# A change to a kernel

A Trainium2 kernel in Tile for eight cores. Each change is traced through the code before it is run; then its result is given, and at the end why.

## The inputs

From the reference program:

~~~python
kernel_name = 'mk_macaron_d1_jaxref_r8_ac37a9'
_drawn_inputs = setup_float32
def setup_float32(seed: int=0):
    np.random.seed(seed)
    _w = jnp.asarray
    def _L0_attn_setup():
        import jax, jax.numpy as jnp
        import numpy as np
        D_MODEL = 128
        NUM_HEADS = 16
        D_K = D_MODEL // NUM_HEADS
        BATCH, SEQ = (2, 256)
        key = jax.random.key(0)
        k = jax.random.split(key, 5)
        std = np.sqrt(2.0 / (D_MODEL + D_MODEL)).astype(np.float32)
        return {'x': jax.random.normal(k[0], (BATCH, SEQ, D_MODEL), dtype=jnp.float32), 'WQ': jax.random.normal(k[1], (D_MODEL, D_MODEL), dtype=jnp.float32) * std, 'WK': jax.random.normal(k[2], (D_MODEL, D_MODEL), dtype=jnp.float32) * std, 'WV': jax.random.normal(k[3], (D_MODEL, D_MODEL), dtype=jnp.float32) * std, 'WO': jax.random.normal(k[4], (D_MODEL, D_MODEL), dtype=jnp.float32) * std}
    _L0_attn_in = _L0_attn_setup()
    def _L0_ffn_setup():
        import jax, jax.numpy as jnp
        import numpy as np
        B, T, D, H, E, TOPK = (2, 256, 128, 256, 8, 2)
        key = jax.random.key(0)
        ks = jax.random.split(key, 5)
        s_in = 1.0 / np.sqrt(D)
        s_hid = 1.0 / np.sqrt(H)
        return {'x': jax.random.normal(ks[0], (B, T, D), dtype=jnp.float32), 'gate_w': jax.random.normal(ks[1], (E, D), dtype=jnp.float32) * s_in, 'w1': jax.random.normal(ks[2], (E, H, D), dtype=jnp.float32) * s_in, 'w2': jax.random.normal(ks[3], (E, D, H), dtype=jnp.float32) * s_hid, 'w3': jax.random.normal(ks[4], (E, H, D), dtype=jnp.float32) * s_in}
    _L0_ffn_in = _L0_ffn_setup()
    _d = {'L0_attn_x': _L0_attn_in['x'], 'L0_attn_WQ': _L0_attn_in['WQ'], 'L0_attn_WK': _L0_attn_in['WK'], 'L0_attn_WV': _L0_attn_in['WV'], 'L0_attn_WO': _L0_attn_in['WO'], 'L0_ffn_gate_w': _L0_ffn_in['gate_w'], 'L0_ffn_w1': _L0_ffn_in['w1'], 'L0_ffn_w2': _L0_ffn_in['w2'], 'L0_ffn_w3': _L0_ffn_in['w3']}
    _x0 = _d['L0_attn_x']
    _d['L0_attn_x'] = jax.random.normal(jax.random.fold_in(jax.random.key(0), 1), (16, 256, 128), dtype=_x0.dtype)
    del _x0
    return _d
def setup_float32(seed=0):
    import zlib
    import numpy as np
    out = dict(_drawn_inputs(seed))
    spreads = {}
    factors = {}
    for name, (base, spread) in spreads.items():
        noise = np.random.default_rng([zlib.crc32(name.encode()), seed]).standard_normal(out[name].shape)
        drawn = base * np.exp(spread * noise) if base else spread * noise
        out[name] = jnp.asarray(drawn.astype(out[name].dtype))
    for name, factor in factors.items():
        out[name] = (out[name] * factor).astype(out[name].dtype)
    return out
def setup_inputs():
    return {k: jnp.asarray(v).astype(jnp.bfloat16) for k, v in setup_float32(0).items()}
~~~

## The kernel

This version passes the check below.

~~~python
import contextlib
import numpy as np
import concourse.bass as bass
import concourse.tile as tile
from concourse import mybir
from concourse.kernels.custom_comms.operand import get_peer_info
from concourse.libnrt import ArmIdentity
BF = mybir.dt.bfloat16
F32 = mybir.dt.float32
I32 = mybir.dt.int32
ALU = mybir.AluOpType
ACT = mybir.ActivationFunctionType
AX = mybir.AxisListType
EPS = 1e-5
E = 8
D = 128
BOUND = 60.0 * np.sqrt(8.0)
ORDER1 = '''
lc j J jv J j gw J jv h7 j h1 jv h5 h2 Jv J h0 h3 jv Jv jv h4 h9 jv g0 j g1 j g3
h8 y0 g2 y1 g4 h6 g5 g6 J y2 y3 J g7 g8 y4 y5 g9 y6 J y7 h11 q0 h10 h13 g11 g10 J J h15 q0v
y8 h12 g13 y9 g15 q0 g12 h14 g14 q0 y10 q0v y11 y12 y13 y14 y15 q1v b0 a a q1v a q0v a q1v b0 a b0 a
q1v a f0 q1 a A A b1 q1 f0 ?0 f0 A f0 A f0 b1 pv A A A b1 f1 p A silu pv w f1 ?1
f1 p
'''
ORDER2 = '''
H0 pv p H6 f1 H2 H3 f1 p H1 H7 P pv G0 p Pv G1 p H4 G2 P H5 G3 p G4 Y0 Pv H8 H10 P
Y1 Y2 Y3 P H15 G5 H9 G7 Y4 G6 P Y5 P H12 G8 P G9 H13 P Y6 G10 Y7 H11 G13 G11 P H14 Y8 G12 Y9
G14 Y10 G15 Y11 Y12 Y13 Y14 Y15
'''
def input_shard_spec():
    return {"L0_attn_x": (("core_a", "core_b", "hbm"), None, None)}
def kernel(tc, ins, outs):
    nc = tc.nc
    x_in, out = ins["L0_attn_x"], outs[0]
    with contextlib.ExitStack() as st:
        P = st.enter_context(tc.sbuf_pool(name="P", bufs=1))
        W = st.enter_context(tc.sbuf_pool(name="W", bufs=2))
        PS = st.enter_context(tc.psum_pool(name="PS", bufs=1))
        def mm(out_, lhsT, rhs, start=True, stop=True, **k):
            nc.tensor.matmul(out_, lhsT, rhs, start=start, stop=stop, skip_group_check=True, **k)
        turn = dict(h=0, m=0, y=0)
        def bank(kind, n, shape, dt, name):
            turn[kind] += 1
            return PS.tile(shape, dt, name=name, tag="%s%d" % (kind, turn[kind] % n), bufs=1)
        def m_tile(shape, dt=F32, name="m"):
            return bank("m", 2, shape, dt, name)
        def h_tile(shape, name="hh", dt=F32):
            return bank("h", 4, shape, dt, name)
        nc.scalar.preload_act_table(ACT.Silu)
        x_bf = P.tile([128, 4, D], BF, name="x_bf")
        for s, q in enumerate((nc.sync, nc.scalar)):
            q.dma_start(
                out=x_bf[:, 2 * s : 2 * s + 2, :], in_=x_in[s, :, :].rearrange("(p t) d -> p t d", t=2)
            )
        gn = P.tile([8, D], BF, name="gn")
        nc.scalar.dma_start(out=gn[:], in_=ins["L0_ffn_gate_w"][:, :])
        w1T = P.tile([128, E, 2, 128], BF, name="w1T")
        w3T = P.tile([128, E, 2, 128], BF, name="w3T")
        w2T = P.tile([128, 2, E, D], BF, name="w2T")
        for w, wT in (("w1", w1T), ("w3", w3T)):
            nc.sync.dma_start_transpose(
                out=wT[:].rearrange("p e c h -> p (e c h)"), in_=ins["L0_ffn_" + w].rearrange("e h d -> (e h) d")
            )
        for c in range(2):
            nc.sync.dma_start_transpose(
                out=w2T[:, c, :, :].rearrange("p e d -> p (e d)"),
                in_=ins["L0_ffn_w2"][:, :, 128 * c : 128 * (c + 1)].rearrange("e d h -> (e d) h"),
            )
        wa = P.tile([128, 4, D], BF, name="wa")
        for i, n in enumerate(("WQ", "WK", "WV", "WO")):
            nc.scalar.dma_start(out=wa[:, i, :], in_=ins["L0_attn_" + n][:, :])
        wz = P.tile([128, 512], BF, name="wz")
        nc.vector.memset(wz[:], 0.0)
        every = P.tile([128, 2, 8, 256], BF, name="every")
        nc.sync.dma_start(
            out=every[:].rearrange("p s r f -> p (s r f)").rearrange("p (a f) -> p a f", f=512),
            in_=wz[:].unsqueeze(1).to_broadcast([128, 8, 512]),
        )
        ones = P.tile([128, 128], BF, name="ones")
        nc.gpsimd.memset(ones[:], 1.0)
        ident = P.tile([128, 128], BF, name="ident")
        nc.gpsimd.affine_select(
            out=ident[:], in_=ones[:], compare_op=ALU.is_equal, fill=0.0, base=0, pattern=[[-1, 128]], channel_multiplier=1
        )
        euler = P.tile([128, 2], F32, name="euler")
        nc.vector.memset(euler[:], float(np.e))
        mhalf = P.tile([128, 2], F32, name="mhalf")
        nc.vector.memset(mhalf[:], -0.5)
        tie = P.tile([1, 2, E], BF, name="tie")
        for e in range(E):
            nc.vector.memset(tie[:, :, e : e + 1], -1e-6 * e)
        cmask = P.tile([128, 128], BF, name="cmask")
        hm16 = P.tile([128, 16], F32, name="hm16")
        ve = P.tile([128, 2, 2, 16, 9], BF, name="ve")
        hm4 = P.tile([128, 4], F32, name="hm4")
        def late_consts():
            for lo, hi, b in ((0, 128, 64), (0, 64, 0), (64, 128, 0)):
                f = 0 if b else 64
                nc.gpsimd.affine_select(
                    out=cmask[lo:hi, f : f + 64], in_=ones[lo:hi, 0:64], compare_op=ALU.is_ge, fill=0.0, base=b,
                    pattern=[[1, 64]], channel_multiplier=-1,
                )
            nc.gpsimd.memset(ve[:], 0.0)
            for t in range(2):
                nc.gpsimd.memset(ve[64 * t : 64 * t + 64, :, t, :, 8:9], 1.0)
            nc.gpsimd.memset(hm16[:], 1.0)
            nc.gpsimd.affine_select(
                out=hm16[:], in_=hm16[:], compare_op=ALU.is_ge, fill=0.0, base=0, pattern=[[-8, 16]],
                channel_multiplier=1,
            )
            nc.gpsimd.affine_select(
                out=hm16[:], in_=hm16[:], compare_op=ALU.is_ge, fill=0.0, base=7, pattern=[[8, 16]],
                channel_multiplier=-1,
            )
            nc.vector.reduce_max(out=hm4[:], in_=hm16[:].rearrange("p (g j) -> p j g", j=4), axis=AX.X)
        gT = P.tile([128, 8], BF, name="gT")
        def vcopy(out_, in_):
            nc.vector.tensor_copy(out=out_, in_=in_)
        on_dve = [False]
        def cp(out_, in_):
            if on_dve[0]:
                nc.vector.tensor_copy(out=out_, in_=in_)
            else:
                nc.scalar.copy(out_, in_)
        def gate_weights():
            gtp = m_tile([128, 8], BF, name="gtp")
            nc.tensor.transpose(gtp[:], gn[:], ident[0:8, 0:8])
            vcopy(gT[:], gtp[:])
        def norm_T(xt, res, tag):
            st6 = W.tile([128, 2, 6], F32, name="st6")
            mv = W.tile([128, 2, 2], F32, name="mv")
            rs = W.tile([128, 2], F32, name="rs")
            ve = W.tile([128, 2], F32, name="ve")
            xn = W.tile([128, 2, D], BF, name="xn" + tag)
            for t in range(2):
                nc.vector.bn_stats(out=st6[:, t, :], in_=xt(t))
            for t in range(2):
                nc.vector.bn_aggr(out=mv[:, t, :], in_=st6[:, t, :])
            nc.vector.tensor_scalar_add(out=ve[:], in0=mv[:, :, 1], scalar1=EPS)
            nc.gpsimd.tensor_tensor(out=rs[:], in0=ve[:], in1=mhalf[:], op=ALU.pow)
            yield
            for t in range(2):
                nc.vector.tensor_scalar(
                    out=xn[:, t, :], in0=xt(t), scalar1=mv[:, t, 0:1], scalar2=rs[:, t : t + 1],
                    op0=ALU.subtract, op1=ALU.mult,
                )
            yield
            pt = m_tile([128, 2, 128], BF, name="ptx")
            for t in range(2):
                nc.tensor.transpose(pt[:, t, :], xn[:, t, :], ident[:])
            xnT = W.tile([128, 256], BF, name="xnT" + tag)
            if tag == "a":
                cp(xnT[:].rearrange("p (q t) -> p t q", t=2), pt[:])
            else:
                cp(xnT[:], pt[:].rearrange("p t q -> p (t q)"))
            res += [xn, xnT]
            yield
        xs_of, nT_of = {}, {}
        def prep(f, s, xt):
            res = nT_of[f, s] = []
            yield from norm_T(xt, res, "f")
            xn, xnT = res
            lp = m_tile([128, 2, E], name="lp")
            for t in range(2):
                mm(lp[:, t, :], xnT[:, t * 128 : (t + 1) * 128], gT[:], start=(t == 0), stop=False)
            mm(lp[:], ones[0:1, :], tie[0:1, :, :], start=False)
            M = W.tile([128, 2, 8], F32, name="M")
            for t in range(2):
                nc.vector.max(out=M[:, t, :], in_=lp[:, t, :])
            sm = W.tile([128, 2], F32, name="sm")
            z = W.tile([128, 2, E], F32, name="zg")
            th = W.tile([128, 2, E], F32, name="th")
            keep = W.tile([128, 2, E], F32, name="keep")
            c = W.tile([128, 2, E], F32, name="c")
            nc.vector.tensor_tensor(out=sm[:], in0=M[:, :, 0], in1=M[:, :, 1], op=ALU.add)
            nc.vector.scalar_tensor_tensor(
                out=z[:], in0=lp[:], scalar=2.0, in1=sm[:].unsqueeze(2).to_broadcast([128, 2, E]),
                op0=ALU.mult, op1=ALU.subtract,
            )
            for t in range(2):
                nc.vector.tensor_scalar(
                    out=keep[:, t, :], in0=lp[:, t, :], scalar1=M[:, t, 1:2], scalar2=0.25, op0=ALU.is_ge, op1=ALU.mult
                )
            yield
            nc.scalar.activation(th[:], z[:], ACT.Tanh, scale=0.5)
            yield
            nc.vector.scalar_tensor_tensor(
                out=c[:], in0=th[:], scalar=1.0, in1=keep[:], op0=ALU.add, op1=ALU.mult
            )
            dg = W.tile([128, 2, E, 128], BF, name="dg")
            xs = W.tile([128, E, 2, 128], BF, name="xs")
            xs_of[f, s] = xs
            groups = ((0, 1), (1, 2), (2, 4), (4, 6), (6, 8))
            for lo, hi in groups:
                nc.gpsimd.affine_select(
                    out=dg[:, :, lo:hi, :], in_=c[:, :, lo:hi].unsqueeze(3).to_broadcast([128, 2, hi - lo, 128]),
                    compare_op=ALU.is_equal, fill=0.0, base=0,
                    pattern=[[0, 2], [0, hi - lo], [-1, 128]], channel_multiplier=1,
                )
            yield
            for lo, hi in groups:
                cb = m_tile([128, hi - lo, 2, 128], name="cb")
                for t in range(2):
                    mm(cb[:, :, t, :], xn[:, t, :], dg[:, t, lo:hi, :])
                cp(xs[:, lo:hi, :, :], cb[:])
                yield
        def ffn(f, finish):
            y_of, u_of, act_of = {}, {}, {}
            units = [(s, e) for s in range(2) for e in range(E)]
            tanh = set()
            def hidden(i, th=False):
                s, e = units[i]
                if th:
                    tanh.add(i)
                if e == 0:
                    y_of[s] = bank("y", 2, [128, 2, D], F32, "y")
                h1 = h_tile([128, 2, 256], "h1")
                for c in range(2):
                    mm(h1[:, c, :], w1T[:, e, c, :], nT_of[f, s][1][:])
                if i in tanh:
                    sl = W.tile([128, 2, 256], F32, name="th1", bufs=3)
                    nc.scalar.activation(sl[:], h1[:], ACT.Tanh, scale=0.5)
                else:
                    sl = W.tile([128, 2, 256], BF, name="sl", bufs=8)
                    nc.scalar.activation(sl[:], h1[:], ACT.Silu)
                act_of[i] = sl, h1
            def gated(i):
                s, e = units[i]
                sl, h1 = act_of.pop(i)
                h3 = h_tile([128, 2, 256], "h3")
                for c in range(2):
                    mm(h3[:, c, :], w3T[:, e, c, :], xs_of[f, s][:, e, :, :])
                u = W.tile([128, 2, 256], BF, name="u", bufs=6)
                if i in tanh:
                    hs = W.tile([128, 2, 256], F32, name="hs")
                    nc.vector.scalar_tensor_tensor(out=hs[:], in0=sl[:], scalar=1.0, in1=h1[:], op0=ALU.add, op1=ALU.mult)
                    nc.vector.scalar_tensor_tensor(out=u[:], in0=h3[:], scalar=0.5, in1=hs[:], op0=ALU.mult, op1=ALU.mult)
                else:
                    nc.vector.tensor_tensor(out=u[:], in0=h3[:], in1=sl[:], op=ALU.mult)
                u_of[i] = u
            def second(i):
                (s, e), u = units[i], u_of.pop(i)
                for c in range(2):
                    for t in range(2):
                        mm(
                            y_of[s][:, t, :], u[:, c, t * 128 : (t + 1) * 128], w2T[:, c, e, :],
                            start=(e == 0 and c == 0 and t == 0), stop=(e == E - 1 and c == 1 and t == 1),
                        )
                if e == E - 1:
                    finish(s, y_of[s])
            return hidden, gated, second
        bnd = P.tile([128, 2, 2], F32, name="bnd")
        bb = P.tile([128, 2], F32, name="bb")
        bmax = P.tile([1, 2], F32, name="bmax")
        safe = P.tile([1, 2], I32, name="safe")
        qk_of, qv_of, in_of, o_of = {}, {}, {}, {}
        def qkv(s, xt):
            res = []
            yield from norm_T(xt, res, "a")
            xT = res[1]
            qk = m_tile([128, 2, 256], name="qk")
            mm(qk[:, 0, :], wa[:, 0, :], xT[:])
            mm(qk[:, 1, :], wa[:, 1, :], xT[:])
            qkT = W.tile([128, 2, 256], BF, name="qkT")
            cp(qkT[:], qk[:])
            yield
            qe = W.tile([128, 4, 256], BF, name="qe")
            for j in range(4):
                nc.vector.tensor_scalar_mul(out=qe[:, j, :], in0=qkT[:, 0, :], scalar1=hm4[:, j : j + 1])
            va = W.tile([128, 2, 16, 9], BF, name="va")
            in_of[s], qk_of[s], qv_of[s] = (qkT, qe, va), qkT, (qkT, qe, va)
            yield
            v = m_tile([128, 3, D], name="v")
            for t, k0 in enumerate((0, 128, 64)):
                mm(v[:, t, :], xT[:, k0 : k0 + 128], wa[:, 2, :])
            nc.gpsimd.memset(va[:, :, :, 8:9], 1.0)
            cp(va[:, :, :, 0:8], v[:, 0:2, :].rearrange("p t (h d) -> p t h d", d=8))
            cp(ve[64:128, s, 1, :, 0:8], v[64:128, 2, :].rearrange("p (h d) -> p h d", d=8))
            nc.gpsimd.tensor_copy(out=ve[0:64, s, 0, :, 0:8], in_=va[0:64, 0, :, 0:8])
            yield
        def bound(s):
            nc.vector.tensor_reduce(
                out=bnd[:, s, :], in_=qk_of[s][:], axis=AX.X, op=ALU.max, apply_absolute_value=True
            )
            nc.vector.tensor_tensor(out=bb[:, s : s + 1], in0=bnd[:, s, 0:1], in1=bnd[:, s, 1:2], op=ALU.mult)
            yield
            hb = m_tile([1, 16], name="hb")
            mm(hb[:], bb[:, s : s + 1], hm16[:])
            yield
            nc.vector.tensor_reduce(out=bmax[:, s : s + 1], in_=hb[:], axis=AX.X, op=ALU.max)
            nc.vector.tensor_single_scalar(out=safe[:, s : s + 1], in_=bmax[:, s : s + 1], scalar=BOUND, op=ALU.is_le)
            yield
        sc = float(1.0 / np.sqrt(8.0))
        def attend(s):
            qkT, qe, va = in_of[s]
            p0 = W.tile([128, 4, 2, 2, 192], BF, name="p0")
            p1 = W.tile([128, 4, 4, 128], BF, name="p1")
            in_of[s] = p0, p1, va
            def first(g2, i):
                for g in (g2, g2 + 1):
                    gs = slice(32 * g, 32 * g + 32)
                    s0 = h_tile([128, 2, 192], "s0")
                    mm(s0[:], qkT[gs, 1, 0:128], qe[gs, 2 * i : 2 * i + 2, 64:256], tile_position=(32 * g, 0))
                    nc.scalar.activation(p0[:, g, i, :, :], s0[:], ACT.Exp, scale=sc)
                nc.gpsimd.affine_select(
                    out=p0[:, g2 : g2 + 2, i, :, 0:64], in_=p0[:, g2 : g2 + 2, i, :, 0:64],
                    compare_op=ALU.is_ge, fill=0.0, base=64,
                    pattern=[[0, 2], [0, 2], [1, 64]], channel_multiplier=-1,
                )
            def second(g2):
                s1 = [h_tile([128, 4, 128], "s1") for _ in range(2)]
                for n, g in enumerate((g2, g2 + 1)):
                    gs = slice(32 * g, 32 * g + 32)
                    mm(s1[n][:, :, 0:64], qkT[gs, 1, 128:256], qe[gs, :, 192:256], tile_position=(32 * g, 0))
                for n, g in enumerate((g2, g2 + 1)):
                    gs = slice(32 * g, 32 * g + 32)
                    for c in (0, 64):
                        mm(
                            s1[n][c : c + 64, :, 64:128], qkT[gs, 1, 2 * c : 2 * c + 64],
                            qe[gs, :, 2 * c : 2 * c + 64], tile_position=(32 * g, c),
                        )
                for n, g in enumerate((g2, g2 + 1)):
                    nc.scalar.activation(p1[:, g, :, :], s1[n][:], ACT.Exp, scale=sc)
            def mask(g2):
                nc.vector.tensor_tensor(
                    out=p1[:, g2 : g2 + 2, :, :], in0=p1[:, g2 : g2 + 2, :, :], op=ALU.mult,
                    in1=cmask[:].unsqueeze(1).unsqueeze(1).to_broadcast([128, 2, 4, 128]),
                )
            for go in (
                lambda: first(0, 0), lambda: first(0, 1), lambda: second(0), lambda: first(2, 0),
                lambda: mask(0), lambda: first(2, 1), lambda: second(2), lambda: mask(2),
            ):
                go()
                yield
        def after(s):
            p0, p1, va = in_of[s]
            o = bank("y", 2, [128, 2, 16, 9], F32, "o")
            hi = slice(64, 128)
            for half in (range(0, 8), range(8, 16)):
                at_ = [(h, h // 4, h % 4 // 2, h % 2) for h in half]
                for h, g, i, j in at_:
                    mm(o[:, 1, h, :], p0[:, g, i, j, 64:192], va[:, 0, h, :], start=(h == 0), stop=False)
                for h, g, i, j in at_:
                    mm(o[0:64, :, h, :], p1[:, g, h % 4, 64:128], ve[:, s, :, h, :], start=False, stop=(h == 15))
                    for t in range(2):
                        mm(
                            o[hi, t, h, :], p1[:, g, h % 4, 0:64] if t else p0[:, g, i, j, 0:64], va[:, t, h, :],
                            start=False, stop=(h == 15 and t == 1), tile_position=(0, 64),
                        )
                if half[0] == 0:
                    yield
            o_of[s] = o
            yield
            rd = W.tile([128, 2, 16], F32, name="rd")
            nc.vector.reciprocal(out=rd[:], in_=o[:, :, :, 8])
            at = W.tile([128, 2, 16, 8], BF, name="at")
            nc.vector.tensor_tensor(
                out=at[:], in0=o[:, :, :, 0:8], in1=rd[:].unsqueeze(3).to_broadcast([128, 2, 16, 8]), op=ALU.mult
            )
            yield
            pt = m_tile([128, 2, 128], BF, name="pta")
            for t in range(2):
                nc.tensor.transpose(pt[:, t, :], at[:, t, :, :].rearrange("p h d -> p (h d)"), ident[:])
            aT = W.tile([128, 256], BF, name="aT")
            vcopy(aT[:], pt[:].rearrange("p t q -> p (t q)"))
            yield
            z = m_tile([128, 2, D], name="z")
            for t in range(2):
                mm(z[:, t, :], aT[:, t::2], wa[:, 3, :])
            resid(x2, z, x1, s)
            yield
        def guarded(s):
            ok = nc.values_load(safe[0:1, s : s + 1], min_val=0, max_val=1)
            with tc.If(ok == 0, preferred_fallthrough_block=False):
                qkT, qe, va = qv_of[s]
                mk = W.tile([128, 2, 256], F32, name="mk")
                nc.gpsimd.memset(mk[:], 0.0)
                for t in range(2):
                    nc.gpsimd.affine_select(
                        out=mk[:, t, :], in_=mk[:, t, :], compare_op=ALU.is_ge, fill=-3e38, base=128 * t,
                        pattern=[[-1, 256]], channel_multiplier=1,
                    )
                with tc.For_i(0, 2, 1) as t, tc.For_i(0, 16, 2) as j:
                    qm = W.tile([128, 2, 128], BF, name="qm")
                    sp = m_tile([128, 2, 256], name="sp")
                    for i in range(2):
                        nc.vector.tensor_scalar_mul(
                            out=qm[:, i, :], in0=qkT[:, 0, bass.ds(t * 128, 128)], scalar1=hm16[:, bass.ds(j + i, 1)]
                        )
                        mm(sp[:, i, :], qm[:, i, :], qkT[:, 1, :])
                    sf = W.tile([128, 2, 256], F32, name="sf")
                    nc.vector.tensor_tensor(
                        out=sf[:], in0=sp[:], in1=mk[:, bass.ds(t, 1), :].to_broadcast([128, 2, 256]), op=ALU.add
                    )
                    mx = W.tile([128, 2], F32, name="mx")
                    nc.vector.reduce_max(out=mx[:], in_=sf[:], axis=AX.X)
                    pe = W.tile([128, 2, 256], BF, name="pe")
                    for i in range(2):
                        nc.vector.tensor_scalar(
                            out=sf[:, i, :], in0=sf[:, i, :], scalar1=mx[:, i : i + 1], scalar2=sc,
                            op0=ALU.subtract, op1=ALU.mult,
                        )
                    nc.gpsimd.tensor_tensor(
                        out=pe[:], in0=euler[:].unsqueeze(2).to_broadcast([128, 2, 256]), in1=sf[:], op=ALU.pow
                    )
                    tp = m_tile([128, 2, 2, 128], BF, name="tp")
                    for i in range(2):
                        for k in range(2):
                            nc.tensor.transpose(tp[:, i, k, :], pe[:, i, 128 * k : 128 * k + 128], ident[:])
                    pT = W.tile([128, 2, 2, 128], BF, name="pT")
                    vcopy(pT[:], tp[:])
                    for i in range(2):
                        for k in range(2):
                            h = bass.ds(j + i, 1)
                            mm(
                                o_of[s][:, bass.ds(t, 1), h, :], pT[:, i, k, :], va[:, k, h, :],
                                start=(k == 0), stop=(k == 1),
                            )
        x1 = P.tile([128, 4, D], F32, name="x1")
        x2 = P.tile([128, 4, D], F32, name="x2")
        x3 = P.tile([128, 4, D], BF, name="x3")
        def resid(dst, ps, src, s):
            nc.vector.tensor_tensor(
                out=dst[:, 2 * s : 2 * s + 2, :], in0=ps[:], in1=src[:, 2 * s : 2 * s + 2, :], op=ALU.add
            )
        def rows(x, s):
            return lambda t: x[:, 2 * s + t, :]
        EN = mybir.EngineType
        phys = {}
        for k in range(128):
            core = ArmIdentity(k, n=128)
            phys[core.logical] = core.pa
        def warm(n):
            for _ in range(n):
                mm(h_tile([128, 512], "warm")[:], wz[:, 0:128], wz[:])
                yield
        def fin1(s, y):
            resid(x1, y, x_bf, s)
        def fin2(s, y):
            resid(x3, y, x2, s)
            for arm in tc.SwitchCoreId([EN.Pool], n=128):
                rank = arm.logical % 8
                root = phys[arm.logical - rank]
                peer = get_peer_info(arm.pa, root)
                cc.remote_dma(
                    every[:, s, rank, :], x3[:, 2 * s : 2 * s + 2, :].rearrange("p t d -> p (t d)"),
                    remote_sem=cc.sems[s], pid=root.pnc, routing_id=root.rid, dma_engine_mask=peer.peer_dma_mask,
                )
                if rank == 0:
                    total = 0
                    for r in range(8):
                        total += bin(get_peer_info(phys[arm.logical + r], root).peer_dma_mask).count("1")
                    cc.wait_inc(cc.sems[s], total, acquire=[every[:, s, :, :]])
        h, g, y = ffn(1, fin1)
        H, G, Y = ffn(2, fin2)
        stages = dict(h=h, g=g, y=y, H=H, G=G, Y=Y, t=lambda i: h(i, True), T=lambda i: H(i, True))
        steps = dict(
            j=prep(1, 0, rows(x_bf, 0)), J=prep(1, 1, rows(x_bf, 1)),
            q0=qkv(0, rows(x1, 0)), q1=qkv(1, rows(x1, 1)), a=attend(0), A=attend(1), f0=after(0), f1=after(1),
            b0=bound(0), b1=bound(1), p=prep(2, 0, rows(x2, 0)), P=prep(2, 1, rows(x2, 1)), w=warm(99),
        )
        def play(order):
            for k in order.split():
                if k[-1] == "v":
                    on_dve[0], k = True, k[:-1]
                if k in steps:
                    next(steps[k])
                elif k == "gw":
                    gate_weights()
                elif k == "lc":
                    late_consts()
                elif k in ("exp", "silu"):
                    nc.scalar.preload_act_table(ACT.Exp if k == "exp" else ACT.Silu)
                elif k[0] == "?":
                    guarded(int(k[1]))
                else:
                    stages[k[0]](int(k[1:]))
                on_dve[0] = False
        with tc.manual_schedule(engines={EN.PE, EN.Activation, EN.DVE, EN.Pool}):
            for _ in range(9):
                next(steps["w"])
            play(ORDER1)
            with tc.collective(
                replica_groups=[list(range(8))], shared_outs=[every[:, 0, :, :], every[:, 1, :, :]], sems=2
            ) as cc:
                play(ORDER2)
                for s in range(2):
                    nc.sync.dma_start(
                        out=out.rearrange("(r s) (p t) d -> s p r (t d)", r=8, t=2)[s], in_=every[:, s, :, :]
                    )
~~~

## The check

Each version is built for the chip and then run in the instruction-level simulator with its race detector on. The run must end, and the outputs must be finite and agree with the reference within bounds. A version can fail by a data race, a semaphore race, a deadlock, NaN or inf, wrong values, a read of memory that it has not written, or a refusal by the build. The simulator fills memory that was never written with NaN and refuses most reads of bytes that still belong to an earlier tile. Tile gives a tile its slot at its first write; tiles of one tag take their slots in the order in which the code first writes them, while other ready work may be reordered; a deadlock over slots is found when the kernel is built.

## Change 1, to the kernel above

~~~diff
--- before.py
+++ after.py
@@ -76,6 +76,19 @@
             out=every[:].rearrange("p s r f -> p (s r f)").rearrange("p (a f) -> p a f", f=512),
             in_=wz[:].unsqueeze(1).to_broadcast([128, 8, 512]),
         )
+        p0_of, p1_of, pz_of = {}, {}, {}
+        ve = P.tile([128, 2, 2, 16, 9], BF, name="ve")
+        nc.sync.dma_start(
+            out=ve[:].rearrange("p s b h d -> p (s b h d)").rearrange("p (a f) -> p a f", f=288),
+            in_=wz[:, 0:288].unsqueeze(1).to_broadcast([128, 2, 288]),
+        )
+        for s in range(2):
+            p0_of[s] = P.tile([128, 4, 2, 2, 256], BF, name="p0_%d" % s)
+            pz_of[s] = P.tile([128, 4, 4, 192], BF, name="p1_%d" % s)
+            p1_of[s] = pz_of[s][:].rearrange("p g h (b q) -> p g h b q", b=3)[:, :, :, 0:3:2, :]
+            z16 = wz[:, 0:64].unsqueeze(1).to_broadcast([128, 16, 64])
+            nc.sync.dma_start(out=p0_of[s][:].rearrange("p g i j q -> p (g i j) q")[:, :, 0:64], in_=z16)
+            nc.sync.dma_start(out=pz_of[s][:].rearrange("p g h q -> p (g h) q")[:, :, 64:128], in_=z16)
         ones = P.tile([128, 128], BF, name="ones")
         nc.gpsimd.memset(ones[:], 1.0)
         ident = P.tile([128, 128], BF, name="ident")
@@ -91,18 +104,14 @@
             nc.vector.memset(tie[:, :, e : e + 1], -1e-6 * e)
         cmask = P.tile([128, 128], BF, name="cmask")
         hm16 = P.tile([128, 16], F32, name="hm16")
-        ve = P.tile([128, 2, 2, 16, 9], BF, name="ve")
         hm4 = P.tile([128, 4], F32, name="hm4")
         def late_consts():
             for lo, hi, b in ((0, 128, 64), (0, 64, 0), (64, 128, 0)):
-                f = 0 if b else 64
+                f = 64 if b else 0
                 nc.gpsimd.affine_select(
                     out=cmask[lo:hi, f : f + 64], in_=ones[lo:hi, 0:64], compare_op=ALU.is_ge, fill=0.0, base=b,
                     pattern=[[1, 64]], channel_multiplier=-1,
                 )
-            nc.gpsimd.memset(ve[:], 0.0)
-            for t in range(2):
-                nc.gpsimd.memset(ve[64 * t : 64 * t + 64, :, t, :, 8:9], 1.0)
             nc.gpsimd.memset(hm16[:], 1.0)
             nc.gpsimd.affine_select(
                 out=hm16[:], in_=hm16[:], compare_op=ALU.is_ge, fill=0.0, base=0, pattern=[[-8, 16]],
@@ -253,7 +262,7 @@
         bb = P.tile([128, 2], F32, name="bb")
         bmax = P.tile([1, 2], F32, name="bmax")
         safe = P.tile([1, 2], I32, name="safe")
-        qk_of, qv_of, in_of, o_of = {}, {}, {}, {}
+        qk_of, qv_of, in_of, o_of, ok_of = {}, {}, {}, {}, {}
         def qkv(s, xt):
             res = []
             yield from norm_T(xt, res, "a")
@@ -276,7 +285,8 @@
             nc.gpsimd.memset(va[:, :, :, 8:9], 1.0)
             cp(va[:, :, :, 0:8], v[:, 0:2, :].rearrange("p t (h d) -> p t h d", d=8))
             cp(ve[64:128, s, 1, :, 0:8], v[64:128, 2, :].rearrange("p (h d) -> p h d", d=8))
-            nc.gpsimd.tensor_copy(out=ve[0:64, s, 0, :, 0:8], in_=va[0:64, 0, :, 0:8])
+            nc.gpsimd.memset(ve[64:128, s, 1, :, 8:9], 1.0)
+            nc.gpsimd.tensor_copy(out=ve[0:64, s, 0, :, :], in_=va[0:64, 0, :, :])
             yield
         def bound(s):
             nc.vector.tensor_reduce(
@@ -293,17 +303,16 @@
         sc = float(1.0 / np.sqrt(8.0))
         def attend(s):
             qkT, qe, va = in_of[s]
-            p0 = W.tile([128, 4, 2, 2, 192], BF, name="p0")
-            p1 = W.tile([128, 4, 4, 128], BF, name="p1")
+            p0, p1 = p0_of[s], p1_of[s]
             in_of[s] = p0, p1, va
             def first(g2, i):
                 for g in (g2, g2 + 1):
                     gs = slice(32 * g, 32 * g + 32)
                     s0 = h_tile([128, 2, 192], "s0")
                     mm(s0[:], qkT[gs, 1, 0:128], qe[gs, 2 * i : 2 * i + 2, 64:256], tile_position=(32 * g, 0))
-                    nc.scalar.activation(p0[:, g, i, :, :], s0[:], ACT.Exp, scale=sc)
+                    nc.scalar.activation(p0[:, g, i, :, 64:256], s0[:], ACT.Exp, scale=sc)
                 nc.gpsimd.affine_select(
-                    out=p0[:, g2 : g2 + 2, i, :, 0:64], in_=p0[:, g2 : g2 + 2, i, :, 0:64],
+                    out=p0[:, g2 : g2 + 2, i, :, 64:128], in_=p0[:, g2 : g2 + 2, i, :, 64:128],
                     compare_op=ALU.is_ge, fill=0.0, base=64,
                     pattern=[[0, 2], [0, 2], [1, 64]], channel_multiplier=-1,
                 )
@@ -311,20 +320,23 @@
                 s1 = [h_tile([128, 4, 128], "s1") for _ in range(2)]
                 for n, g in enumerate((g2, g2 + 1)):
                     gs = slice(32 * g, 32 * g + 32)
-                    mm(s1[n][:, :, 0:64], qkT[gs, 1, 128:256], qe[gs, :, 192:256], tile_position=(32 * g, 0))
+                    mm(s1[n][:, :, 64:128], qkT[gs, 1, 128:256], qe[gs, :, 192:256], tile_position=(32 * g, 0))
                 for n, g in enumerate((g2, g2 + 1)):
                     gs = slice(32 * g, 32 * g + 32)
                     for c in (0, 64):
                         mm(
-                            s1[n][c : c + 64, :, 64:128], qkT[gs, 1, 2 * c : 2 * c + 64],
+                            s1[n][c : c + 64, :, 0:64], qkT[gs, 1, 2 * c : 2 * c + 64],
                             qe[gs, :, 2 * c : 2 * c + 64], tile_position=(32 * g, c),
                         )
                 for n, g in enumerate((g2, g2 + 1)):
-                    nc.scalar.activation(p1[:, g, :, :], s1[n][:], ACT.Exp, scale=sc)
+                    nc.scalar.activation(
+                        p1[:, g, :, :, :], s1[n][:].rearrange("p h (b q) -> p h b q", b=2), ACT.Exp, scale=sc
+                    )
             def mask(g2):
                 nc.vector.tensor_tensor(
-                    out=p1[:, g2 : g2 + 2, :, :], in0=p1[:, g2 : g2 + 2, :, :], op=ALU.mult,
-                    in1=cmask[:].unsqueeze(1).unsqueeze(1).to_broadcast([128, 2, 4, 128]),
+                    out=p1[:, g2 : g2 + 2, :, :, :].rearrange("p g h b q -> p (g h) b q"),
+                    in0=p1[:, g2 : g2 + 2, :, :, :].rearrange("p g h b q -> p (g h) b q"), op=ALU.mult,
+                    in1=cmask[:].rearrange("p (b q) -> p b q", b=2).unsqueeze(1).to_broadcast([128, 8, 2, 64]),
                 )
             for go in (
                 lambda: first(0, 0), lambda: first(0, 1), lambda: second(0), lambda: first(2, 0),
@@ -335,20 +347,15 @@
         def after(s):
             p0, p1, va = in_of[s]
             o = bank("y", 2, [128, 2, 16, 9], F32, "o")
-            hi = slice(64, 128)
-            for half in (range(0, 8), range(8, 16)):
-                at_ = [(h, h // 4, h % 4 // 2, h % 2) for h in half]
-                for h, g, i, j in at_:
-                    mm(o[:, 1, h, :], p0[:, g, i, j, 64:192], va[:, 0, h, :], start=(h == 0), stop=False)
-                for h, g, i, j in at_:
-                    mm(o[0:64, :, h, :], p1[:, g, h % 4, 64:128], ve[:, s, :, h, :], start=False, stop=(h == 15))
-                    for t in range(2):
-                        mm(
-                            o[hi, t, h, :], p1[:, g, h % 4, 0:64] if t else p0[:, g, i, j, 0:64], va[:, t, h, :],
-                            start=False, stop=(h == 15 and t == 1), tile_position=(0, 64),
-                        )
-                if half[0] == 0:
+            for h in range(16):
+                g, i, j = h // 4, h % 4 // 2, h % 2
+                mm(o[:, 1, h, :], p0[:, g, i, j, 128:256], va[:, 0, h, :], start=(h == 0), stop=False)
+                mm(o[:, 0, h, :], p0[:, g, i, j, 0:128], va[:, 0, h, :], start=False, stop=False)
+                mm(o[:, 1, h, :], pz_of[s][:, g, h % 4, 64:192], va[:, 1, h, :], start=False, stop=False)
+                mm(o[:, :, h, :], pz_of[s][:, g, h % 4, 0:128], ve[:, s, :, h, :], start=False, stop=(h == 15))
+                if h == 7:
                     yield
+                    ok_of[s] = nc.values_load(safe[0:1, s : s + 1], min_val=0, max_val=1)
             o_of[s] = o
             yield
             rd = W.tile([128, 2, 16], F32, name="rd")
@@ -370,8 +377,7 @@
             resid(x2, z, x1, s)
             yield
         def guarded(s):
-            ok = nc.values_load(safe[0:1, s : s + 1], min_val=0, max_val=1)
-            with tc.If(ok == 0, preferred_fallthrough_block=False):
+            with tc.If(ok_of[s] == 0, preferred_fallthrough_block=False):
                 qkT, qe, va = qv_of[s]
                 mk = W.tile([128, 2, 256], F32, name="mk")
                 nc.gpsimd.memset(mk[:], 0.0)
~~~

### Trace

1. Hunks in order.
 - Setup: `ve` moves up and is zeroed by a sync DMA. New P tiles `p0_0`, `p0_1` ([128,4,2,2,256]) and `p1_0`, `p1_1` ([128,4,4,192]), each with a zero block from a DMA of `wz`.
 - `late_consts`: halves of `cmask` swap; the Pool memsets of `ve` go.
 - `qkv`: new memset of `ve[64:128, s, 1, :, 8:9]`; the Pool copy takes 9 columns.
 - `attend`: tiles come from P, p0 columns shift by 64, the two halves of `s1` swap, `p1` becomes a two-block view.
 - `after`: four full-height matmuls per head; `values_load` moves here from `guarded`.

2. Shapes of the zero DMAs. `ve` holds 2·2·16·9 = 576 elements per partition, viewed as 2×288 against `[128, 2, 288]`: equal. `p0` viewed as 16 rows of 256, columns 0:64, gives [128,16,64]; `pz` as 16 rows of 192, columns 64:128, gives [128,16,64]; `z16` is [128,16,64]. The source repeats with step 0, while each destination element is named once, which is the side where repetition would be unsafe by the Trainium skill's DMA page. The source dtype is BF, so no cast is asked of the sync queue. About 2048 runs per DMA over 16 engines is 128 each.

3. Is every byte written before PE reads it? `p0[..., 0:64]` comes from DMA and `p0[..., 64:256]` from the Exp: all 256 columns. `p1_of` takes `0:3:2` of three blocks, so blocks 0 and 2 (columns 0:64, 128:192), and the DMA fills block 1. `ve` is zeroed whole. All of these are tiles, so the waits between DMA, ACT, DVE, Pool and PE come from Tile. P has one slot per distinct name, and the two values of `s` have separate tiles, so no slot is reused.

4. Query mapping in `first`. xT columns are in token order because of "p (q t) -> p t q". `s0` is keys 0..127 by queries 64..255, written to columns 64:256, so column equals query. The select at 64:128 with base 64 keeps 64 + q − k ≥ 0, where q = 0 is query 64: causal. Columns 128:256 need no mask. The Pool operand is [128,2,2,64] with pattern counts 2, 2, 64: they match.

5. `second`: `s1[:, :, 64:128]` is keys 128..255 by queries 192..255. `s1[0:64, :, 0:64]` is keys 0..63, queries 0..63; `s1[64:128, :, 0:64]` is qkT 128:192 by qe 128:192. Each head pair of `g` has its own bank, so the two row tiles never share one. Each matmul starts its own output and none accumulates, so a cleared bit harms nothing.
 The Exp reads [128,4,2,64] and writes p1[:, g] of strides 192, 128, 1: same shape. Block 0 gets the two diagonals, block 2 the queries 192..255.

6. Does `cmask` follow the swap? With b = 64, f = 64: 64 + q − k ≥ 0 over all partitions, correct for keys 128+k and queries 192+q. With b = 0, f = 0: q − k for each half, correct for both diagonals. All 128 columns are written. The `mask` operands are [128,8,2,64]; g stride 768 = 4·192, so (g h) merges to three free dims. Both SBUF inputs start at partition 0, so no quadrant mismatch arises.

7. `ve` values. b = 0: partitions 0:64 hold keys 0..63 of `va` with column 8 equal to 1, since the memset of `va` precedes the copy; the rest zero. b = 1: partitions 64:128 hold v[64:128, 2], xT columns 128..191, plus the new ones; the rest zero. The Pool copy stays within the same partitions.

8. `after`, h = 0. `start=True` on `o[:, 1, 0, :]` clears the bank over all four quadrants (o is 1152 bytes, one bank). `o[:, 0, 0, :]` then finds clear bits and overwrites, which is the zero-region rule of the Trainium skill's PSUM page. The next two add where bits are set. At h = 7 and h = 15 the columns of `o[:, 1, h, :]` and `o[:, 0, h, :]` are again clear at first touch, and nothing between restarts the bank.
 Sums: t = 0, queries 0..63 get zeros from p0[0:64] plus block 0 by ve b = 0; queries 64..127 get p0[64:128] plus block 1, zero. t = 1, queries 128..191 get p0 keys 0..127, block 1 zero, block 0 by ve b = 1; queries 192..255 get p0 plus block 2 by va[:, 1]. Every causal key enters once. In the last matmul, rows of block 0 multiply finite values by zero for the wrong b.

9. Is all of p ready at each half? Seven `a` precede the first `f0`, so mask(0) (g 0, 1) is done for h 0..7; the eighth `a`, mask(2), precedes the second `f0`. Likewise seven `A` precede the first `f1`, and the eighth stands before the second. The sixth `q0v`, which writes `ve` for s = 0, precedes `f0`; the sixth `q1` stands before `f1`.

10. Could `ok_of[s]` be missing, or `safe` unwritten, when read? The load runs on the second `f`, after the yield at h = 7. `?0` follows the second `f0`, and three `b0` lie earlier. `?1` follows the second `f1`, and the third `b1` comes before the first `f1`. In the changed part of `after` the yields remain one mid-loop and one right after the loop, so later steps keep their place. The wait on `safe` now sits inside the PE stream, but its producer is earlier in the order, so no cycle. The value is loaded in the block that its `tc.If` ends, with no other branch between.

11. Space. Removed from W: 2·(6144 + 4096) = 20480 bytes; added to P: 2·(8192 + 6144) = 28672. P sums to about 60 KB, W to about 59 KB, far from 208 KiB. PSUM tags are unchanged.

12. Remaining: matmul operands `o[:, :, h, :]` and `ve[:, s, :, h, :]` are both [128,2,9]; lhsT slices are 128 contiguous columns. The DMA queue gains six transfers behind the weight transposes, which costs time only.

13. The riskiest new access is the PE read `pz_of[s][:, g, h % 4, 64:192]`, crossing a DMA-zeroed block and one written through the strided view `p1_of`. The zero DMA into `[:, :, 64:128]` and the view `0:3:2` of the same tile close it. A residual doubt is the builder's handling of the moved register load. No fault was found, and the forecast is a pass.

Verdict before the run: it passes the check (chance of passing: 87 in 100).

### Result

The version passed the check.

## Why change 1 passed

A near version read memory that it had not written, or went out of bounds:

~~~text
concourse.bass_interp.WorkerFailure: Worker process crashed during simulation: 1 (exit code 1), 2 (exit code 1), 3 (exit code 1), 4 (exit code 1), 5 (exit code 1), 6 (exit code 1), 7 (exit code 1), 8 (exit code 1)
Worker 1 raised RuntimeError: Attempt to read data for sbuf tensor ve_154 (id: 26) accessed memory that's potentially conflicting with
- ve_125 (line 80, id: 14)
(The other workers' errors are in this exception's `raised`, and on stderr.)
~~~

From that version to this one:

~~~diff
--- before.py
+++ after.py
@@ -105,5 +105,4 @@
         cmask = P.tile([128, 128], BF, name="cmask")
         hm16 = P.tile([128, 16], F32, name="hm16")
-        ve = P.tile([128, 2, 2, 16, 9], BF, name="ve")
         hm4 = P.tile([128, 4], F32, name="hm4")
         def late_consts():
@@ -264,5 +263,5 @@
         bmax = P.tile([1, 2], F32, name="bmax")
         safe = P.tile([1, 2], I32, name="safe")
-        qk_of, qv_of, in_of, o_of = {}, {}, {}, {}
+        qk_of, qv_of, in_of, o_of, ok_of = {}, {}, {}, {}, {}
         def qkv(s, xt):
             res = []
@@ -357,4 +356,5 @@
                 if h == 7:
                     yield
+                    ok_of[s] = nc.values_load(safe[0:1, s : s + 1], min_val=0, max_val=1)
             o_of[s] = o
             yield
@@ -378,6 +378,5 @@
             yield
         def guarded(s):
-            ok = nc.values_load(safe[0:1, s : s + 1], min_val=0, max_val=1)
-            with tc.If(ok == 0, preferred_fallthrough_block=False):
+            with tc.If(ok_of[s] == 0, preferred_fallthrough_block=False):
                 qkT, qe, va = qv_of[s]
                 mk = W.tile([128, 2, 256], F32, name="mk")
~~~

It could most easily have broken at `mm(o[:, :, h, :], pz_of[s][:, g, h % 4, 0:128], ve[:, s, :, h, :], ...)`, which reads both `b` halves of `ve` on all 128 partitions. `qkv` writes only `ve[64:128, s, 1, ...]` and `ve[0:64, s, 0, ...]`; the other halves must come from the setup DMA of `wz`. So every access must mean one tile. Here `ve` is declared once in `P`, ahead of that DMA, and the old declaration beside `hm16` is deleted.

The near version kept both declarations. The DMA zeroed the first tile; the name then passed to a second tile of the same name in pool `P`, which has `bufs=1`, so by the language's tag rule both share one slot. The second tile was written only in part, and its remaining bytes still belonged to the first. The message says this: a read of `ve_154` conflicts with `ve_125`. It names tiles, not the instruction; the reader is likely the matmul above.

The other differing lines move `values_load` and do not bear on `ve`.

In the original kernel `nc.gpsimd.memset(ve[:], 0.0)` zeroed the only `ve` tile of `P`. That the two tiles share bytes is in the message; that they share a slot follows from the tag rule and the two declarations.

On a chip. No chip run of this version is shown, and a pass in the simulator leaves that open.

The trace in hindsight. Step 3 decided it: "`ve` is zeroed whole" and "one slot per distinct name". It did not say outright that only one declaration of `ve` remains in `P`, the point on which the near version broke; step 1 records it as a move.

Step 2 is false in "About 2048 runs per DMA": that holds for the four zero-block DMAs (128·16), while the `ve` DMA has 128·2 = 256 runs, 16 per engine. Step 12 is false in "six transfers": the change adds five, one for `ve` and two for each of two `s`.

The pass settles, for the simulator, step 13's doubt about the moved register load. Step 11's sizes recount correctly. Step 5 is false in "Each head pair of `g` has its own bank": in `second` each `g` has one bank, which holds all four of its heads; that the two row tiles never share a bank still holds. Step 9 is false in "The sixth `q0v`": `ORDER1` has only three `q0v`, and the one meant is the sixth `q0` step, the third of those; its place before `f0` is right.

To carry over. When a tile's zero fill is moved ahead of its old declaration in a pool with `bufs=1`, check that the old declaration of the same name is gone, so that the fill, the partial writes and the full-height read all use one tile.
